# First image taken out of the per-engine batch loops, with the waits on earlier images left out of that copy

A Trainium2 kernel in raw Bass, reviewed for correctness before it was run.

## The reference

~~~python
import numpy as np
import jax
import jax.numpy as jnp
def _softmax(x, axis=-1):
    return jax.nn.softmax(x, axis=axis)
def _gelu(x):
    return jax.nn.gelu(x, approximate=True)
def _silu(x):
    return jax.nn.silu(x)
def _sigmoid(x):
    return jax.nn.sigmoid(x)
def _layernorm(x, axis=-1, eps=1e-05):
    m = jnp.mean(x, axis=axis, keepdims=True)
    v = jnp.var(x, axis=axis, keepdims=True)
    return (x - m) / jnp.sqrt(v + eps)
def _scatter_add(tgt, idx, src, axis=0):
    return tgt.at[idx].add(src)
def _segment_sum(src, seg, n):
    return jax.ops.segment_sum(src, seg, n)
kernel_name = 'mk_vit_tower_d1_tok_img512_r4_fe20cc'
def setup_inputs(seed: int=0):
    np.random.seed(seed)
    _w = jnp.asarray
    def _rec_inputs():
        import jax
        import jax.numpy as jnp
        _rk = jax.random.key(seed)
        x = -0.000477451 + 1.00034 * jax.random.normal(jax.random.fold_in(_rk, 1), (8, 32, 32, 29), jnp.float32)
        return x
    x = _rec_inputs()
    def _L0_tok_setup():
        import jax, jax.numpy as jnp
        import numpy as np
        import math
        H, W_DIM, D_MODEL, B = (32, 32, 128, 128)
        F_TOTAL = 29
        SEQ_LEN = H * W_DIM
        def make_pe(seq_len: int, d_model: int) -> jnp.ndarray:
            position = np.arange(seq_len, dtype=np.float32)[:, None]
            div_term = np.exp(np.arange(0, d_model, 2, dtype=np.float32) * (-math.log(10000.0) / d_model))
            pe = np.zeros((seq_len, d_model), dtype=np.float32)
            pe[:, 0::2] = np.sin(position * div_term)
            pe[:, 1::2] = np.cos(position * div_term)
            return jnp.asarray(pe)
        key = jax.random.key(seed)
        k1, k2 = jax.random.split(key)
        state_tensor = jax.random.normal(k1, (B, H, W_DIM, F_TOTAL), dtype=jnp.float32)
        W = jax.random.normal(k2, (F_TOTAL, D_MODEL), dtype=jnp.float32) * 0.05
        return {'state_tensor': state_tensor, 'W': W}
    _L0_tok_all = _L0_tok_setup()
    _L0_tok_in = {k: v for k, v in _L0_tok_all.items() if k in ('W',)}
    del _L0_tok_all
    def _L0_attn_setup():
        import math
        import jax, jax.numpy as jnp
        import numpy as np
        B, N_COLS, CHANNELS, NUM_HEADS = (128, 128, 128, 8)
        D_HEAD = CHANNELS // NUM_HEADS
        key = jax.random.key(seed)
        ks = jax.random.split(key, 9)
        s = 1.0 / math.sqrt(CHANNELS)
        x = jax.random.normal(ks[0], (B, N_COLS, CHANNELS), dtype=jnp.float32)
        Wq = jax.random.uniform(ks[1], (CHANNELS, CHANNELS), jnp.float32, -s, s)
        bq = jax.random.uniform(ks[2], (CHANNELS,), jnp.float32, -s, s)
        Wk = jax.random.uniform(ks[3], (CHANNELS, CHANNELS), jnp.float32, -s, s)
        bk = jax.random.uniform(ks[4], (CHANNELS,), jnp.float32, -s, s)
        Wv = jax.random.uniform(ks[5], (CHANNELS, CHANNELS), jnp.float32, -s, s)
        bv = jax.random.uniform(ks[6], (CHANNELS,), jnp.float32, -s, s)
        Wo = jax.random.uniform(ks[7], (CHANNELS, CHANNELS), jnp.float32, -s, s)
        bo = jax.random.uniform(ks[8], (CHANNELS,), jnp.float32, -s, s)
        return {'x': x, 'Wq': Wq, 'bq': bq, 'Wk': Wk, 'bk': bk, 'Wv': Wv, 'bv': bv, 'Wo': Wo, 'bo': bo}
    _L0_attn_all = _L0_attn_setup()
    _L0_attn_in = {k: v for k, v in _L0_attn_all.items() if k in ('Wq', 'bq', 'Wk', 'bk', 'Wv', 'bv', 'Wo', 'bo')}
    del _L0_attn_all
    def _L0_ffn_setup():
        import jax, jax.numpy as jnp
        import numpy as np
        B, T, C = (8, 256, 128)
        H = 256
        G, EG = (2, 4)
        E = G * EG
        K = 2
        LN_EPS = 1e-05
        def _swiglu(x):
            a, b = jnp.split(x, 2, axis=-1)
            return jax.nn.silu(a) * b
        key = jax.random.key(seed)
        ks = jax.random.split(key, 8)
        n = lambda k, shape, s: jax.random.normal(k, shape, dtype=jnp.float32) * s
        return {'x': n(ks[0], (B, T, C), 1.0), 'ln_scale': jnp.ones((C,), jnp.float32), 'ln_bias': jnp.zeros((C,), jnp.float32), 'shared_in_w': n(ks[1], (2 * H, C), 0.02), 'shared_out_w': n(ks[2], (C, H), 0.02), 'shared_out_b': jnp.zeros((C,), jnp.float32), 'expert_in_w': n(ks[3], (2 * H, C), 0.02), 'expert_out_weight': n(ks[4], (E, C, H), 0.02), 'expert_out_bias': jnp.zeros((E, C), jnp.float32), 'group_gate_w': n(ks[5], (G, C), 0.02), 'expert_gate_w': n(ks[6], (E, C), 0.02), 'group_bias': jnp.zeros((G,), jnp.float32), 'expert_bias': jnp.zeros((E,), jnp.float32)}
    _L0_ffn_all = _L0_ffn_setup()
    _L0_ffn_in = {k: v for k, v in _L0_ffn_all.items() if k in ('ln_scale', 'ln_bias', 'shared_in_w', 'shared_out_w', 'shared_out_b', 'expert_in_w', 'expert_out_weight', 'expert_out_bias', 'group_gate_w', 'expert_gate_w', 'group_bias', 'expert_bias')}
    del _L0_ffn_all
    return {'x': x, 'L0_tok_W': _L0_tok_in['W'], 'L0_attn_Wq': _L0_attn_in['Wq'], 'L0_attn_bq': _L0_attn_in['bq'], 'L0_attn_Wk': _L0_attn_in['Wk'], 'L0_attn_bk': _L0_attn_in['bk'], 'L0_attn_Wv': _L0_attn_in['Wv'], 'L0_attn_bv': _L0_attn_in['bv'], 'L0_attn_Wo': _L0_attn_in['Wo'], 'L0_attn_bo': _L0_attn_in['bo'], 'L0_ffn_ln_scale': _L0_ffn_in['ln_scale'], 'L0_ffn_ln_bias': _L0_ffn_in['ln_bias'], 'L0_ffn_shared_in_w': _L0_ffn_in['shared_in_w'], 'L0_ffn_shared_out_w': _L0_ffn_in['shared_out_w'], 'L0_ffn_shared_out_b': _L0_ffn_in['shared_out_b'], 'L0_ffn_expert_in_w': _L0_ffn_in['expert_in_w'], 'L0_ffn_expert_out_weight': _L0_ffn_in['expert_out_weight'], 'L0_ffn_expert_out_bias': _L0_ffn_in['expert_out_bias'], 'L0_ffn_group_gate_w': _L0_ffn_in['group_gate_w'], 'L0_ffn_expert_gate_w': _L0_ffn_in['expert_gate_w'], 'L0_ffn_group_bias': _L0_ffn_in['group_bias'], 'L0_ffn_expert_bias': _L0_ffn_in['expert_bias']}
def reference(x, L0_tok_W, L0_attn_Wq, L0_attn_bq, L0_attn_Wk, L0_attn_bk, L0_attn_Wv, L0_attn_bv, L0_attn_Wo, L0_attn_bo, L0_ffn_ln_scale, L0_ffn_ln_bias, L0_ffn_shared_in_w, L0_ffn_shared_out_w, L0_ffn_shared_out_b, L0_ffn_expert_in_w, L0_ffn_expert_out_weight, L0_ffn_expert_out_bias, L0_ffn_group_gate_w, L0_ffn_expert_gate_w, L0_ffn_group_bias, L0_ffn_expert_bias):
    import jax
    import jax.numpy as jnp
    def _L0_tok_ref(state_tensor, W):
        import jax, jax.numpy as jnp
        import numpy as np
        import math
        H, W_DIM, D_MODEL, B = (32, 32, 128, 128)
        F_TOTAL = 29
        SEQ_LEN = H * W_DIM
        def make_pe(seq_len: int, d_model: int) -> jnp.ndarray:
            position = np.arange(seq_len, dtype=np.float32)[:, None]
            div_term = np.exp(np.arange(0, d_model, 2, dtype=np.float32) * (-math.log(10000.0) / d_model))
            pe = np.zeros((seq_len, d_model), dtype=np.float32)
            pe[:, 0::2] = np.sin(position * div_term)
            pe[:, 1::2] = np.cos(position * div_term)
            return jnp.asarray(pe)
        b, h, w, f = state_tensor.shape
        s = h * w
        x = state_tensor.reshape(b, s, f)
        emb = jnp.einsum('bsf,fd->bsd', x, W)
        pe = make_pe(s * 2, W.shape[1])[:s]
        return emb + pe[None, :, :]
    def _L0_attn_ref(x, Wq, bq, Wk, bk, Wv, bv, Wo, bo):
        import math
        import jax, jax.numpy as jnp
        import numpy as np
        B, N_COLS, CHANNELS, NUM_HEADS = (128, 128, 128, 8)
        D_HEAD = CHANNELS // NUM_HEADS
        b, n, c = x.shape
        h, d = (NUM_HEADS, D_HEAD)
        def split_heads(t):
            return t.reshape(b, n, h, d).transpose(0, 2, 1, 3)
        Q = split_heads(x @ Wq + bq)
        K = split_heads(x @ Wk + bk)
        V = split_heads(x @ Wv + bv)
        scores = jnp.einsum('bhqd,bhkd->bhqk', Q, K)
        causal = jnp.tril(jnp.ones((n, n), dtype=jnp.float32))
        mask = (1.0 - causal) * -100000.0
        attn = jax.nn.softmax((scores + mask) / math.sqrt(d), axis=-1)
        out = jnp.einsum('bhqk,bhkd->bhqd', attn, V)
        out = out.transpose(0, 2, 1, 3).reshape(b, n, c)
        return out @ Wo + bo
    def _L0_ffn_ref(x, ln_scale, ln_bias, shared_in_w, shared_out_w, shared_out_b, expert_in_w, expert_out_weight, expert_out_bias, group_gate_w, expert_gate_w, group_bias, expert_bias):
        import jax, jax.numpy as jnp
        import numpy as np
        B, T, C = (8, 256, 128)
        H = 256
        G, EG = (2, 4)
        E = G * EG
        K = 2
        LN_EPS = 1e-05
        def _swiglu(x):
            a, b = jnp.split(x, 2, axis=-1)
            return jax.nn.silu(a) * b
        Bx, Tx, Cx = x.shape
        S = Bx * Tx
        flat = x.reshape(S, Cx)
        mu = flat.mean(-1, keepdims=True)
        var = ((flat - mu) ** 2).mean(-1, keepdims=True)
        flat = (flat - mu) * jax.lax.rsqrt(var + LN_EPS) * ln_scale + ln_bias
        h_shared = _swiglu(flat @ shared_in_w.T)
        out_shared = h_shared @ shared_out_w.T + shared_out_b
        g_logits = flat @ group_gate_w.T + group_bias
        g_idx = jnp.argmax(g_logits, axis=-1)
        e_logits = (flat @ expert_gate_w.T).reshape(S, G, EG)
        e_sel = jnp.take_along_axis(e_logits, g_idx[:, None, None], axis=1)[:, 0, :]
        e_sel = e_sel + expert_bias.reshape(G, EG)[g_idx]
        e_probs = jax.nn.softmax(e_sel, axis=-1)
        topv, topi = jax.lax.top_k(e_probs, K)
        topv = topv / (topv.sum(-1, keepdims=True) + 1e-08)
        disp = g_idx[:, None] * EG + topi
        h_expert = _swiglu(flat @ expert_in_w.T)
        rows = jnp.arange(S)[:, None]
        comb = jnp.zeros((S, E), flat.dtype).at[rows, disp].add(topv)
        cnt = jnp.zeros((S, E), flat.dtype).at[rows, disp].add(1.0)
        routed = cnt @ expert_out_bias
        for e in range(E):
            routed = routed + comb[:, e:e + 1] * (h_expert @ expert_out_weight[e].T)
        return (out_shared + routed).reshape(Bx, Tx, Cx)
    h = _L0_tok_ref(x, L0_tok_W)
    h = h + _L0_attn_ref(_layernorm(h, axis=-1), L0_attn_Wq, L0_attn_bq, L0_attn_Wk, L0_attn_bk, L0_attn_Wv, L0_attn_bv, L0_attn_Wo, L0_attn_bo)
    h = h + _L0_ffn_ref(_layernorm(h, axis=-1), L0_ffn_ln_scale, L0_ffn_ln_bias, L0_ffn_shared_in_w, L0_ffn_shared_out_w, L0_ffn_shared_out_b, L0_ffn_expert_in_w, L0_ffn_expert_out_weight, L0_ffn_expert_out_bias, L0_ffn_group_gate_w, L0_ffn_expert_gate_w, L0_ffn_group_bias, L0_ffn_expert_bias)
    return h
_drawn_inputs = setup_inputs
def setup_inputs(seed=0):
    import zlib
    import numpy as np
    out = dict(_drawn_inputs(seed))
    spreads = {'L0_ffn_ln_scale': (1.0, 0.2),
     'L0_ffn_ln_bias': (0.0, 0.1),
     'L0_ffn_shared_out_b': (0.0, 0.283),
     'L0_ffn_expert_out_bias': (0.0, 0.1),
     'L0_ffn_group_bias': (0.0, 0.1),
     'L0_ffn_expert_bias': (0.0, 0.1)}
    factors = {'L0_attn_bq': 7.963,
     'L0_attn_bk': 64.0,
     'L0_ffn_shared_in_w': 5.006,
     'L0_ffn_shared_out_w': 4.85,
     'L0_ffn_expert_in_w': 7.006,
     'L0_ffn_expert_out_weight': 7.197}
    for name, (base, spread) in spreads.items():
        noise = np.random.default_rng([zlib.crc32(name.encode()), seed]).standard_normal(out[name].shape)
        drawn = base * np.exp(spread * noise) if base else spread * noise
        out[name] = jnp.asarray(drawn.astype(out[name].dtype))
    for name, factor in factors.items():
        out[name] = (out[name] * factor).astype(out[name].dtype)
    return out
~~~

## The kernel before

This version passed the check below.

Parts that the change does not touch are left out, as marked.

~~~python
from contextlib import ExitStack
import numpy as np
import concourse.bass as bass
from concourse import mybir
F32 = mybir.dt.float32
F32R = mybir.dt.float32r
ALU = mybir.AluOpType
ACT = mybir.ActivationFunctionType
AX = mybir.AxisListType
P = 128
B, S, F = 8, 1024, 29
TILES = S // P
HALF = 512
HT = HALF // P
HEADS, DH = 8, 16
G4 = 4
HID = 256
EXPERTS, GROUPS, EG = 8, 2, 4
NGATE = GROUPS + EXPERTS
ODD = 64
STACK = ODD + 3 * DH
SHIFT = P - 2
EPS = 1e-5
MASK = -100000.0
VW = 32
UNITS = [(0, 0), (0, 1), (1, 1), (1, 0)]
SCORE_STEPS = [(u, HT * half + t, j) for u, (g, half) in enumerate(UNITS) for t in range(HT) for j in range(G4)]
PROB_STEPS = [(u, kt) for u, (g, half) in enumerate(UNITS) for kt in range(HT * (half + 1))]
NS, NP_, NU = len(SCORE_STEPS), len(PROB_STEPS), len(UNITS)
UNIT_S = NS // NU
DIAG = [k for k, (u, kt) in enumerate(PROB_STEPS) if kt >= HT * UNITS[u][1]]
LAST_OF_UNIT = {max(k for k, (u, _) in enumerate(PROB_STEPS) if u == v): v for v in range(NU)}
MAX_LAG = 3
PROB_LAG = 7
PT_SLOTS = 2
def prob_columns(k):
    u, kt = PROB_STEPS[k]
    q0 = max(0, kt * P - UNITS[u][1] * HALF)
    return q0, min(q0, HALF - 256)
def attention_order():
    order, s, k, turned = [], 0, 0, 0
    vector_t = scalar_t = 0.0
    while s < NS or k < NP_:
        if turned < NU and (s >= min(NS, UNIT_S * (turned + 1) + MAX_LAG)):
            order.append(("turn", turned))
            turned += 1
            continue
        ready = k < NP_ and s >= min(NS, UNIT_S * (PROB_STEPS[k][0] + 1) + PROB_LAG)
        if ready and (scalar_t <= vector_t or s == NS):
            order.append(("prob", k))
            scalar_t += 4 * ((HALF - prob_columns(k)[0]) / 1.2 + 51)
            k += 1
        else:
            if not ready:
                scalar_t = max(scalar_t, vector_t)
            order.append(("score", s))
            vector_t += (SCORE_STEPS[s][1] + 1) * P * 1.05 + 77
            s += 1
    return order
ATTENTION = attention_order()
FRONT = [("emb",), ("turn1", 0), ("turn1", 1), ("qk", 0), ("qk", 1), ("v",)]
TAIL = [("in", 0), ("route",), ("in", 1), ("in", 2), ("in", 3), ("in", 4), ("counts", 0), ("in", 5), ("counts", 1),
        ("in", 6), ("in", 7), ("shared", 0), ("expert", 0), ("expert", 1), ("expert", 2), ("expert", 3),
        ("shared", 1), ("expert", 4), ("expert", 5), ("expert", 6), ("expert", 7)]
WOVEN = {("in", 3): [("emb",)], ("expert", 0): [("turn1", 0), ("turn1", 1)], ("expert", 1): [("qk", 0)],
         ("expert", 2): [("qk", 1)], ("expert", 3): [("v",)]}
IN_STEPS = [(kind, c, half) for half in range(2) for kind in (1, 0) for c in range(HID // P)]
def woven_tail(with_front):
    out = []
    for st in TAIL:
        out.append((st, 0))
        if with_front:
            out += [(f, 1) for f in WOVEN.get(st, [])]
    return out
def build(nc, x_t, tok_w, pos, wq, wk, wv, wo, bq, bk, bv, bo, ln_s, ln_b, w_in, w_shared, w_expert, w_bias,
          w_gate, b_gate, out):
    with ExitStack() as ctx:
        def sb(name, shape, dt=F32):
            return ctx.enter_context(nc.sbuf_tensor(name, shape, dt))
        def sem(name):
            return ctx.enter_context(nc.semaphore(name))
        bank = [ctx.enter_context(nc.psum_tensor(f"bank{n}", [P, HALF], F32)) for n in (4, 5, 6, 7)]
        pair = [ctx.enter_context(nc.psum_tensor(f"pair{n}", [P, 2 * HALF], F32)) for n in range(2)]
# ... lines 84 to 200 left out
        CONSTS = 7
        ROUTE = 20
# ... lines 203 to 213 left out
        def _(sp):
            def load_x(i):
                sp.dma_start(x_sb[:], x_t[:, bass.ds(i * S, S)]).then_inc(x_in, 16)
            load_x(0)
            for dst, src in ((tokw_sb, tok_w), (pos_sb, pos), (wq_sb, wq), (wk_sb, wk), (bq_sb, bq), (bk_sb, bk),
                             (wv_sb, wv), (bv_sb, bv), (bo_sb, bo)):
                sp.dma_start(dst[:], src).then_inc(w_in1, 16)
            for dst, src in ((wo_sb, wo), (lns_sb, ln_s), (lnb_sb, ln_b), (win_sb, w_in), (wshared_sb, w_shared),
                             (wex_sb, w_expert), (wbias_sb, w_bias), (wgate_sb, w_gate), (bgate_sb, b_gate)):
                sp.dma_start(dst if dst is win_sb or dst is wex_sb else dst[:], src).then_inc(w_in2, 16)
            sp.wait_ge(const_made, CONSTS)
            for n in range(HEADS // 2):
                sp.dma_start(words(k_stack[SHIFT:P, n, :]), words(minus1[:])).then_inc(ones_in, 16)
            def stacks(i, more):
                sp.wait_ge(qkh_made, i * 4 + 4)
                sp.wait_ge(qkl_made, i * 4 + 4)
                if more:
                    load_x(i + 1)
                for hd in range(HEADS):
                    rows = slice(hd * DH, (hd + 1) * DH)
                    for n, (qp, kp) in enumerate(((qk_h, qk_h), (qk_h, qk_l), (qk_l, qk_h))):
                        to = slice(hd % 2 * ODD + n * DH, hd % 2 * ODD + (n + 1) * DH)
                        sp.dma_start(words(q_stack[to, hd, :]), words(qp[rows, 0, :])).then_inc(stack_in[hd // G4], 16)
                        sp.dma_start(words(k_stack[to, hd // 2, :]), words(kp[rows, 1, :])).then_inc(stack_in[hd // G4], 16)
            def maxima(i):
                for u, (g, half) in enumerate(UNITS):
                    sp.wait_ge(ml_made, i * NU + u + 1)
                    for row, part in ((SHIFT, mrow_h), (SHIFT + 1, mrow_l)):
                        for j in range(G4):
                            dst = q_stack[row:row + 1, g * G4 + j, halfs(half)].rearrange("a (t q) -> a t q", q=P)
                            sp.dma_start(words(dst), words(part[j * HT:(j + 1) * HT, u, :])).then_inc(m_in, 16)
            def stores(i):
                for half in range(2):
                    sp.wait_ge(ex_step, i * TILES * EXPERTS + (half + 1) * HT * EXPERTS)
                    sp.dma_start(out_v[i, :, tiles(half), :], acc[:, tiles(half), :]).then_inc(out_done, 16)
            stacks(0, True)
            with sp.Fori(0, B - 2) as i:
                maxima(i)
                stacks(i + 1, True)
                stores(i)
            maxima(B - 2)
            stacks(B - 1, False)
            stores(B - 2)
            maxima(B - 1)
            stores(B - 1)
            sp.wait_ge(out_done, B * 2 * 16)
        @block.tensor
        def _(pe):
            def split_mm(dst, wh, wl, xh, xl, first=True, last=True):
                nc.tensor.matmul(dst, wh, xh, start=first, stop=False)
                nc.tensor.matmul(dst, wl, xh, start=False, stop=False)
                return nc.tensor.matmul(dst, wh, xl, start=False, stop=last)
            def front(i, st):
                kind = st[0]
                if kind == "emb":
                    pe.wait_ge(x_in, (i + 1) * 16)
                    for half, dst in ((0, b6), (1, b7)):
                        for t in range(HT):
                            mm = nc.tensor.matmul(dst[:, t * P:(t + 1) * P],
                                                  x_sb[:, (half * HT + t) * P:(half * HT + t + 1) * P],
                                                  tokw_sb[:], start=True, stop=True)
                        mm.then_inc(front_mm, 1)
                if kind == "turn1":
# ... lines 277 to 289 left out
                if kind == "v":
                    for half, dst in ((0, b6), (1, b7)):
                        pe.wait_ge(front_act, i * 6 + 5 + half)
                        for t in range(HT):
                            mm = nc.tensor.matmul(dst[:, t * P:(t + 1) * P],
                                                  zt[:, (half * HT + t) * P:(half * HT + t + 1) * P],
                                                  wv_sb[:], start=True, stop=True)
                        mm.then_inc(front_mm, 1)
            def score(i, s):
                u, t, j = SCORE_STEPS[s]
                hd = UNITS[u][0] * G4 + j
                if s == 0:
                    pe.wait_ge(stack_in[0], (i + 1) * 384)
                    pe.wait_ge(ex_step, i * TILES * EXPERTS)
                if s == 2 * UNIT_S:
                    pe.wait_ge(stack_in[1], (i + 1) * 384)
                if s >= 2:
                    pe.wait_ge(s_taken, i * NS + s - 1)
                n = max(256, (t + 1) * P)
                cuts = [0, n] if n <= HALF else [0, HALF if n >= HALF + 256 else HALF - P, n]
                for a, b in zip(cuts, cuts[1:]):
                    for c, d in ([(a, b)] if a >= HALF or b <= HALF else [(a, HALF), (HALF, b)]):
                        mm = nc.tensor.matmul(pair[s % 2][:, c:d], q_stack[0:STACK, hd, t * P:(t + 1) * P],
                                              k_stack[0:STACK, hd // 2, c:d], start=True, stop=True)
                mm.then_inc(s_ready, 1)
            def turn(i, u):
                if u == 0:
                    pe.wait_ge(v_made, i * 2 + 2)
                else:
                    pe.wait_ge(ml_made, i * NU + u)
                pe.wait_ge(s_taken, i * NS + (u + 1) * UNIT_S)
                nc.tensor.transpose(b7[0:UNIT_S, 0:P], mx[:, u * UNIT_S:(u + 1) * UNIT_S], ident[:]).then_inc(m_turned, 1)
            def prob(i, k):
                u, kt = PROB_STEPS[k]
                g, half = UNITS[u]
                q0, c0 = prob_columns(k)
                if kt == 0:
                    pe.wait_ge(m_in, i * NU * 128 + (u + 1) * 128)
                if k == 0:
                    pe.wait_ge(base_made, i * 2)
                for j in range(G4):
                    p = k * G4 + j
                    if p >= 2:
                        pe.wait_ge(exp_done, i * NP_ * G4 + p - 1)
                    hd = g * G4 + j
                    nc.tensor.matmul((b4, b5)[p % 2][:, c0:HALF], k_stack[:, hd // 2, kt * P:(kt + 1) * P],
                                     q_stack[:, hd, half * HALF + c0:(half + 1) * HALF],
                                     start=True, stop=True).then_inc(st_ready, 1)
            def weigh(i, k):
                u, kt = PROB_STEPS[k]
# ... lines 340 to 342 left out
                if k in DIAG:
                    pe.wait_ge(mask_done, i * len(DIAG) + DIAG.index(k) + 1)
                if kt == 0 and u == 0:
                    pe.wait_ge(v_made, i * 2 + 2)
                if kt == 0 and u > 0:
                    pe.wait_ge(pv_taken, i * NU + u)
                for j in range(G4):
# ... lines 350 to 352 left out
                mm.then_inc(pv_done, 1)
            def attention(i):
                weighed = 0
                for what, n in ATTENTION:
                    if what == "score":
                        score(i, n)
                    elif what == "turn":
                        turn(i, n)
                    else:
                        prob(i, n)
                        if n >= 1:
                            weigh(i, n - 1)
                weigh(i, NP_ - 1)
            def post(i):
                pe.wait_ge(s_taken, (i + 1) * NS)
                for n in range(HT):
# ... lines 369 to 389 left out
                for half, dst in ((0, b4), (1, b5)):
# ... lines 391 to 393 left out
                    mm.then_inc(z2t_ready, 1)
                pe.wait_ge(h2_made, i * 2 + 2)
                pe.wait_ge(z2t_made, i * 2 + 2)
                for t in range(TILES):
                    mm = nc.tensor.matmul(b6[:, t * NGATE:(t + 1) * NGATE], z2t[:, t * P:(t + 1) * P], wgate_sb[:],
                                          start=True, stop=True)
                mm.then_inc(gl_ready, 1)
            def tail(i, st):
                kind = st[0]
                if kind == "in":
# ... lines 404 to 410 left out
                    if q >= 2:
                        pe.wait_ge(hid_made, i * 8 + q - 1)
                    for ab in range(2):
                        w0 = ex * 2 * HID + ab * HID + c * P
# ... lines 415 to 417 left out
                if kind == "counts":
# ... lines 419 to 423 left out
                    for t in range(HT):
                        mm = nc.tensor.transpose(b5[0:EXPERTS + 1, t * P:(t + 1) * P], cnt[:, half * HT + t, :], ident[:])
                    mm.then_inc(cnt_ready, 1)
                if kind == "shared":
                    half = st[1]
                    pe.wait_ge(hid_made, i * 8 + 8)
                    pe.wait_ge(cnt_taken, i * 2 + 2)
                    for t in range(HT):
                        tt = half * HT + t
                        dst = (b4, b5)[half][:, t * P:(t + 1) * P]
                        for c in range(HID // P):
                            nc.tensor.matmul(dst, hid[:, 0, c, tt * P:(tt + 1) * P], wshared_sb[:, c, :],
                                             start=(c == 0), stop=False)
                        mm = nc.tensor.matmul(dst, cnt_t[:, tt * P:(tt + 1) * P], wbias_sb[:], start=False, stop=True)
                    mm.then_inc(shared_ready, 1)
                if kind == "expert":
# ... lines 440 to 443 left out
                    if t >= 2:
                        pe.wait_ge(ex_step, (i * TILES + t - 1) * EXPERTS)
                    tok = slice(t * P, (t + 1) * P)
                    for g in range(GROUPS):
                        dst = pair[t % 2][:, g * HALF:(g + 1) * HALF]
                        w = slice(g * HALF, (g + 1) * HALF)
                        for c in range(HID // P):
                            nc.tensor.matmul(dst, hid_h[:, c, tok], wex_h[:, c, w], start=(c == 0), stop=False)
                            nc.tensor.matmul(dst, hid_h[:, c, tok], wex_l[:, c, w], start=False, stop=False)
                            mm = nc.tensor.matmul(dst, hid_l[:, c, tok], wex_h[:, c, w], start=False,
                                                  stop=(c == HID // P - 1))
                    mm.then_inc(ex_ready, 1)
            pe.wait_ge(w_in1, 9 * 16)
            pe.wait_ge(const_made, CONSTS)
            front(0, FRONT[0])
            pe.wait_ge(wsplit_qk, 4)
            for st in FRONT[1:]:
                front(0, st)
            pe.wait_ge(ones_in, HEADS // 2 * 16)
            pe.wait_ge(w_in2, 9 * 16)
            pe.wait_ge(wsplit_h, 2)
            pe.wait_ge(wsplit_l, 2)
            with pe.Fori(0, B - 1) as i:
                attention(i)
                post(i)
                for st, nxt in woven_tail(True):
                    front(i + 1, st) if nxt else tail(i, st)
            attention(B - 1)
            post(B - 1)
            for st, _ in woven_tail(False):
                tail(B - 1, st)
        @block.vector
        def _(dve):
            dve.wait_ge(w_in1, 9 * 16)
            for n, w in enumerate((wq_sb, wk_sb)):
                nc.vector.tensor_copy(wqk_h[:, n, :], w[:]).then_inc(wsplit_qk, 1)
            dve.wait_ge(wsplit_qk, 2)
            for n, w in enumerate((wq_sb, wk_sb)):
                nc.vector.tensor_tensor(wqk_l[:, n, :], w[:], wqk_h[:, n, :].bitcast(F32),
                                        ALU.subtract).then_inc(wsplit_qk, 1)
            def front(i, st):
                kind = st[0]
                if kind == "emb":
# ... lines 487 to 522 left out
            def maxima_split(i, u):
# ... lines 524 to 526 left out
                nc.vector.tensor_tensor(mrow_l[:, u, :], b7[0:UNIT_S, 0:P], mrow_h[:, u, :].bitcast(F32),
                                        ALU.subtract).then_inc(ml_made, 1)
            def attention(i):
                split = 0
                for s in range(NS + 1):
                    if split < NU and s >= min(NS, UNIT_S * (split + 1) + MAX_LAG):
                        maxima_split(i, split)
                        split += 1
# ... lines 535 to 543 left out
            def post(i):
                for n in range(HT):
                    dve.wait_ge(to_ready, i * HT + n + 1)
                    src = pair[n // 2][:, (n % 2) * HALF:(n % 2 + 1) * HALF].rearrange("p (k w) -> p k w", w=VW)
                    rc = rec[:, 2 * n:2 * n + 2, :].rearrange("p t h -> p (t h)")
                    nc.vector.reciprocal(rc, src[:, :, DH]).then_inc(rec_made, 1)
                    dve.wait_ge(rec_made, i * HT + n + 1)
                    nc.vector.tensor_tensor(an[:, 2 * n:2 * n + 2, :].rearrange("p t (h d) -> p (t h) d", d=DH),
                                            src[:, :, 0:DH], rc.unsqueeze(2).to_broadcast([P, 2 * HEADS, DH]),
                                            ALU.mult).then_inc(an_made, 1)
                dve.wait_ge(hb_made, i + 1)
                dve.wait_ge(out_done, i * 32)
                for half, src in ((0, b6), (1, b7)):
                    dve.wait_ge(o_ready, i * 2 + half + 1)
                    nc.vector.tensor_tensor(h2[:, tiles(half), :], src[:].rearrange("p (t c) -> p t c", c=P),
                                            hb[:, tiles(half), :], ALU.add).then_inc(h2_made, 1)
                for half in range(2):
                    dve.wait_ge(h2_made, i * 2 + half + 1)
                    for t in range(half * HT, (half + 1) * HT):
                        nc.vector.bn_stats(stats2[:, t, :], h2[:, t, :]).then_inc(stat2, 1)
                alone(dve, stat2, (i + 1) * TILES)
# ... lines 565 to 573 left out
            def route(i):
# ... lines 575 to 579 left out
                def outer(ap, by):
                    a = ap.unsqueeze(3 if by == "i" else 2)
                    return a.to_broadcast([P, TILES, EG, EG])
                def sq(ap):
                    return ap.rearrange("p t (i j) -> p t i j", j=EG)
                dve.wait_ge(gl_ready, i + 1)
                then(nc.vector.tensor_tensor(gl[:], b6[:, 0:TILES * NGATE].rearrange("p (t n) -> p t n", n=NGATE),
# ... lines 587 to 610 left out
                then(nc.vector.tensor_reduce(tsum[:], topp[:], AX.X, ALU.add))
                nc.vector.tensor_tensor(cnt[:, :, 0:EXPERTS].rearrange("p t (g e) -> p t g e", e=EG),
                                        top[:].unsqueeze(2).to_broadcast([P, TILES, GROUPS, EG]), gmb, ALU.mult)
                then(nc.vector.tensor_scalar(tden[:], tsum[:], 1e-8, None, ALU.add))
# ... lines 615 to 623 left out
            def tail(i, st):
                kind = st[0]
                if kind == "route":
                    route(i)
                    weights(i)
                if kind == "in":
                    q = st[1]
                    ex, c, half = IN_STEPS[q]
                    ab = pair[q % 2]
                    dve.wait_ge(tanh_done, i * 8 + q + 1)
                    dve.wait_ge(hid_made, i * 8 + q)
                    nc.vector.scalar_tensor_tensor(gate[:], th[:, q % 2, :], 1.0, ab[:, 0:HALF], ALU.add,
                                                   ALU.mult).then_inc(gate_made, 1)
                    dve.wait_ge(gate_made, i * 8 + q + 1)
                    nc.vector.scalar_tensor_tensor(hid[:, ex, c, halfs(half)], gate[:], 0.5, ab[:, HALF:2 * HALF],
                                                   ALU.mult, ALU.mult).then_inc(hid_made, 1)
                    if ex:
                        dve.wait_ge(hid_made, i * 8 + q + 1)
                        nc.vector.tensor_copy(hid_h[:, c, halfs(half)], hid[:, 1, c, halfs(half)]).then_inc(hidh_made, 1)
                if kind == "shared":
                    half = st[1]
                    dve.wait_ge(shared_ready, i * 2 + half + 1)
                    nc.vector.tensor_tensor(acc[:, tiles(half), :], (b4, b5)[half][:].rearrange("p (t c) -> p t c", c=P),
                                            h2[:, tiles(half), :], ALU.add).then_inc(base_made, 1)
                    dve.wait_ge(base_made, i * 2 + half + 1)
                if kind == "expert":
                    t = st[1]
                    dve.wait_ge(ex_ready, i * TILES + t + 1)
                    if t == 0:
                        dve.wait_ge(wsel_made, 2 * i + 2)
                    for e in range(EXPERTS):
                        n = t * EXPERTS + e
                        if e:
                            dve.wait_ge(ex_step, i * TILES * EXPERTS + n)
                        nc.vector.scalar_tensor_tensor(acc[:, t, :], pair[t % 2][:, e * P:(e + 1) * P],
                                                       comb[:, t, e // EG, e % EG:e % EG + 1], acc[:, t, :],
                                                       ALU.mult, ALU.add).then_inc(ex_step, 1)
            dve.wait_ge(const_made, CONSTS)
            for st in FRONT:
                front(0, st)
            dve.wait_ge(w_in2, 9 * 16)
            with dve.Fori(0, B - 1) as i:
                attention(i)
                post(i)
                for st, nxt in woven_tail(True):
                    front(i + 1, st) if nxt else tail(i, st)
            attention(B - 1)
            post(B - 1)
            for st, _ in woven_tail(False):
                tail(B - 1, st)
        @block.scalar
        def _(act):
            def front(i, st):
                kind = st[0]
                if kind == "turn1":
                    half = st[1]
                    act.wait_ge(front_mm, i * 10 + 3 + half)
                    nc.scalar.copy(zt[:, halfs(half)], (b6, b7)[half][:]).then_inc(front_act, 1)
                if kind == "qk":
                    half = st[1]
                    for w, src, bias in ((0, b6, bq_sb), (1, b7, bk_sb)):
                        act.wait_ge(front_mm, i * 10 + 5 + 2 * half + w)
                        nc.scalar.activation(qk[:, w, halfs(half)], src[:], ACT.Identity,
                                             bias=bias[:, 0:1]).then_inc(front_act, 1)
            def attention(i):
                taken = 0
                def take(u):
                    g, half = UNITS[u]
                    last = max(k for k, (uu, _) in enumerate(PROB_STEPS) if uu == u)
                    act.wait_ge(pv_done, i * NP_ + last + 1)
                    nc.scalar.copy(ot[:, g, halfs(half)], b6[:]).then_inc(pv_taken, 1)
                for k, (u, kt) in enumerate(PROB_STEPS):
                    q0, _ = prob_columns(k)
                    if k >= PT_SLOTS:
                        act.wait_ge(pv_done, i * NP_ + k - 1)
                    else:
                        act.wait_ge(pv_done, i * NP_)
                    for j in range(G4):
                        p = k * G4 + j
                        act.wait_ge(st_ready, i * NP_ * G4 + p + 1)
                        nc.scalar.activation(pt[:, k % PT_SLOTS, j, q0:HALF], (b4, b5)[p % 2][:, q0:HALF], ACT.Exp,
                                             scale=0.25).then_inc(exp_done, 1)
                    if kt == 0 and u > 0:
                        take(u - 1)
                take(NU - 1)
            def post(i):
                for half, src in ((0, b4), (1, b5)):
                    act.wait_ge(ant_ready, i * 2 + half + 1)
                    nc.scalar.copy(ant[:, halfs(half)], src[:]).then_inc(ant_made, 1)
                for half, src in ((0, b4), (1, b5)):
                    act.wait_ge(z2t_ready, i * 2 + half + 1)
                    nc.scalar.activation(z2t[:, halfs(half)], src[:], ACT.Identity, bias=lnb_sb[:, 0:1],
                                         scale=lns_sb[:, 0:1]).then_inc(z2t_made, 1)
            def tail(i, st):
                kind = st[0]
                if kind == "route":
                    act.wait_ge(route_step, i * ROUTE + 7)
                    nc.scalar.activation(eprob[:], esub[:], ACT.Exp).then_inc(eexp_done, 1)
                if kind == "in":
                    q = st[1]
                    act.wait_ge(in_ready, i * 8 + q + 1)
                    nc.scalar.activation(th[:, q % 2, :], pair[q % 2][:, 0:HALF], ACT.Tanh,
                                         scale=0.5).then_inc(tanh_done, 1)
                if kind == "counts":
                    half = st[1]
                    act.wait_ge(cnt_ready, i * 2 + half + 1)
                    nc.scalar.copy(cnt_t[:, halfs(half)], b5[0:EXPERTS + 1, :]).then_inc(cnt_taken, 1)
            act.wait_ge(w_in1, 9 * 16)
            for st in FRONT:
                front(0, st)
            act.wait_ge(w_in2, 9 * 16)
            nc.scalar.copy(win_h[:], win_sb).then_inc(wsplit_h, 1)
            nc.scalar.copy(wex_h[:], wex_sb).then_inc(wsplit_h, 1)
            with act.Fori(0, B - 1) as i:
                attention(i)
                post(i)
                for st, nxt in woven_tail(True):
                    front(i + 1, st) if nxt else tail(i, st)
            attention(B - 1)
            post(B - 1)
            for st, _ in woven_tail(False):
                tail(B - 1, st)
        @block.gpsimd
        def _(pool):
            zeroed = sem_zero
            nc.gpsimd.memset(ident[:], 0.0).then_inc(zeroed, 1)
            nc.gpsimd.memset(causal[:], 0.0).then_inc(zeroed, 1)
            nc.gpsimd.memset(tri[:], 1.0).then_inc(zeroed, 1)
            nc.gpsimd.memset(v[:], 0.0).then_inc(zeroed, 1)
            nc.gpsimd.memset(words(q_stack[:]), 0.0).then_inc(zeroed, 1)
            nc.gpsimd.memset(words(k_stack[:]), 0.0).then_inc(zeroed, 1)
            pool.wait_ge(zeroed, 6)
            nc.gpsimd.affine_select(out=ident[:], in_=ident[:], compare_op=ALU.not_equal, fill=1.0, base=0,
                                    pattern=[[-1, P]], channel_multiplier=1).then_inc(const_made, 1)
# ... lines 758 to 764 left out
            nc.gpsimd.memset(words(minus1[:]), -1.0).then_inc(const_made, 1)
            nc.gpsimd.memset(cnt[:, :, EXPERTS:EXPERTS + 1], 1.0).then_inc(const_made, 1)
            pool.wait_ge(const_made, CONSTS)
            pool.wait_ge(w_in1, 9 * 16)
            def front(i, st):
                kind = st[0]
                if kind == "emb":
                    alone(pool, mv_made, (i + 1) * TILES)
                    nc.gpsimd.tensor_scalar(var1[:], mv[:, :, 1], EPS, None, ALU.add).then_inc(var_made, 1)
                    pool.wait_ge(var_made, i + 1)
                    nc.gpsimd.tensor_tensor(rs1[:], var1[:], half_pow[:], ALU.pow).then_inc(rs_made, 1)
                    pool.wait_ge(h2_made, i * 2)
                    nc.gpsimd.tensor_tensor(hb[:], h[:], bo_sb[:].unsqueeze(1).to_broadcast([P, TILES, P]),
                                            ALU.add).then_inc(hb_made, 1)
                if kind == "turn1":
                    half = st[1]
                    pool.wait_ge(zth_made, i * 2 + half + 1)
                    nc.gpsimd.tensor_tensor(zt_l[:, halfs(half)], zt[:, halfs(half)], zt_h[:, halfs(half)].bitcast(F32),
                                            ALU.subtract).then_inc(ztl_made, 1)
                if kind == "qk":
                    half = st[1]
                    for w in range(2):
                        pool.wait_ge(qkh_made, i * 4 + 2 * half + w + 1)
                        nc.gpsimd.tensor_tensor(qk_l[:, w, halfs(half)], qk[:, w, halfs(half)],
                                                qk_h[:, w, halfs(half)].bitcast(F32), ALU.subtract).then_inc(qkl_made, 1)
            def attention(i):
                for n, k in enumerate(DIAG):
                    u, kt = PROB_STEPS[k]
                    q0, _ = prob_columns(k)
                    alone(pool, exp_done, i * NP_ * G4 + (k + 1) * G4)
                    d = pt[:, k % PT_SLOTS, :, q0:q0 + P]
                    nc.gpsimd.affine_select(out=d, in_=d, compare_op=ALU.is_ge, fill=0.0, base=0,
                                            pattern=[[0, G4], [1, P]], channel_multiplier=-1).then_inc(mask_done, 1)
            def post(i):
                def then(ins, n):
                    ins.then_inc(ln2_step, 1)
                    pool.wait_ge(ln2_step, i * 6 + n)
                alone(pool, mv2_made, (i + 1) * TILES)
                then(nc.gpsimd.tensor_scalar(t1[:], mv2[:, :, 1], EPS, None, ALU.add), 1)
                then(nc.gpsimd.tensor_tensor(t2[:], t1[:], half_pow[:], ALU.pow), 2)
                then(nc.gpsimd.tensor_tensor(t3[:], mv2[:, :, 1], t2[:], ALU.mult), 3)
                nc.gpsimd.tensor_tensor(t4[:], t3[:], t2[:], ALU.mult).then_inc(ln2_step, 1)
                alone(pool, ln2_step, i * 6 + 4)
                nc.gpsimd.tensor_scalar(t4e[:], t4[:], EPS, None, ALU.add).then_inc(ln2_mid, 1)
                pool.wait_ge(ln2_mid, i + 1)
                then(nc.gpsimd.tensor_tensor(t5[:], t4e[:], half_pow[:], ALU.pow), 5)
                then(nc.gpsimd.tensor_tensor(t6[:], t5[:], t2[:], ALU.mult), 6)
                for half in range(2):
                    pool.wait_ge(z2h_made, i * 2 + half + 1)
                    nc.gpsimd.tensor_tensor(z2t_l[:, halfs(half)], z2t[:, halfs(half)],
                                            z2t_h[:, halfs(half)].bitcast(F32), ALU.subtract).then_inc(z2l_made, 1)
            def tail(i, st):
                if st[0] == "in":
                    ex, c, half = IN_STEPS[st[1]]
                    if ex:
                        n = [q for q, s in enumerate(IN_STEPS) if s[0]].index(st[1])
                        pool.wait_ge(hidh_made, i * 4 + n + 1)
                        nc.gpsimd.tensor_tensor(hid_l[:, c, halfs(half)], hid[:, 1, c, halfs(half)],
                                                hid_h[:, c, halfs(half)].bitcast(F32), ALU.subtract).then_inc(hidl_made, 1)
            for st in FRONT:
                front(0, st)
            pool.wait_ge(wsplit_h, 1)
            nc.gpsimd.tensor_tensor(win_l[:], win_sb, win_h[:].bitcast(F32), ALU.subtract).then_inc(wsplit_l, 1)
            pool.wait_ge(wsplit_h, 2)
            nc.gpsimd.tensor_tensor(wex_l[:], wex_sb, wex_h[:].bitcast(F32), ALU.subtract).then_inc(wsplit_l, 1)
            with pool.Fori(0, B - 1) as i:
                attention(i)
                post(i)
                for st, nxt in woven_tail(True):
                    front(i + 1, st) if nxt else tail(i, st)
            attention(B - 1)
            post(B - 1)
            for st, _ in woven_tail(False):
                tail(B - 1, st)
def position_table():
    import math
    position = np.arange(2 * S, dtype=np.float32)[:, None]
    div_term = np.exp(np.arange(0, P, 2, dtype=np.float32) * (-math.log(10000.0) / P))
    pe = np.zeros((2 * S, P), dtype=np.float32)
    pe[:, 0::2] = np.sin(position * div_term)
    pe[:, 1::2] = np.cos(position * div_term)
    return np.ascontiguousarray(pe[:S].reshape(TILES, P, P).transpose(1, 0, 2))
def kernel(**inputs):
    import numpy as _np
    import concourse.bacc as _bacc
    from concourse import mybir as _mybir
    from concourse.bass_utils import run_bass_kernel_spmd as _run
    a = {k: _np.asarray(w) for k, w in inputs.items()}
    def rows(w):
        return _np.broadcast_to(w[None, :], (P, w.shape[0]))
    def column(w):
        return w.reshape(P, 1)
    laid = {
        "x_t": a["x"].reshape(B * S, F).T,
# ... lines 859 to 865 left out
        "w_shared": a["L0_ffn_shared_out_w"].T.reshape(HID // P, P, P).transpose(1, 0, 2),
        "w_expert": a["L0_ffn_expert_out_weight"].transpose(2, 0, 1).reshape(HID // P, P, EXPERTS * P).transpose(1, 0, 2),
        "w_bias": _np.concatenate([a["L0_ffn_expert_out_bias"], a["L0_ffn_shared_out_b"][None, :]], 0),
        "w_gate": _np.concatenate([a["L0_ffn_group_gate_w"], a["L0_ffn_expert_gate_w"]], 0).T,
# ... lines 870 to 873 left out
    for name, w in laid.items():
        w = _np.ascontiguousarray(w)
        arrays[name] = w
        args.append(nc.dram_tensor(name, w.shape, _mybir.dt.from_np(w.dtype), kind="ExternalInput").ap())
    args.append(nc.dram_tensor("out", (B, S, P), _mybir.dt.float32, kind="ExternalOutput").ap())
# ... lines 879 to 882 left out
~~~

## The change

The kernel processes eight images, and each compute engine ran images 0 to 6 in a hardware loop with the last image written out after it. This version also writes image 0 out ahead of the loop on every queue, so its semaphore targets become constants and the loop on the compute engines covers images 1 to 6. A helper `later(i)` recognises the constant first image and drops the waits that only guard buffers against a previous image. The repeated loop body becomes one function `image(i, another)` per engine.

~~~diff
--- before.py
+++ after.py
@@ -36,8 +36,10 @@
 def prob_columns(k):
     u, kt = PROB_STEPS[k]
     q0 = max(0, kt * P - UNITS[u][1] * HALF)
     return q0, min(q0, HALF - 256)
+def later(i):
+    return not (isinstance(i, int) and i == 0)
 def attention_order():
     order, s, k, turned = [], 0, 0, 0
     vector_t = scalar_t = 0.0
     while s < NS or k < NP_:
@@ -246,9 +248,12 @@
                 for half in range(2):
                     sp.wait_ge(ex_step, i * TILES * EXPERTS + (half + 1) * HT * EXPERTS)
                     sp.dma_start(out_v[i, :, tiles(half), :], acc[:, tiles(half), :]).then_inc(out_done, 16)
             stacks(0, True)
-            with sp.Fori(0, B - 2) as i:
+            maxima(0)
+            stacks(1, True)
+            stores(0)
+            with sp.Fori(1, B - 2) as i:
                 maxima(i)
                 stacks(i + 1, True)
                 stores(i)
             maxima(B - 2)
@@ -299,9 +304,10 @@
                 u, t, j = SCORE_STEPS[s]
                 hd = UNITS[u][0] * G4 + j
                 if s == 0:
                     pe.wait_ge(stack_in[0], (i + 1) * 384)
-                    pe.wait_ge(ex_step, i * TILES * EXPERTS)
+                    if later(i):
+                        pe.wait_ge(ex_step, i * TILES * EXPERTS)
                 if s == 2 * UNIT_S:
                     pe.wait_ge(stack_in[1], (i + 1) * 384)
                 if s >= 2:
                     pe.wait_ge(s_taken, i * NS + s - 1)
@@ -325,9 +331,10 @@
                 q0, c0 = prob_columns(k)
                 if kt == 0:
                     pe.wait_ge(m_in, i * NU * 128 + (u + 1) * 128)
                 if k == 0:
-                    pe.wait_ge(base_made, i * 2)
+                    if later(i):
+                        pe.wait_ge(base_made, i * 2)
                 for j in range(G4):
                     p = k * G4 + j
                     if p >= 2:
                         pe.wait_ge(exp_done, i * NP_ * G4 + p - 1)
@@ -452,8 +459,13 @@
                             nc.tensor.matmul(dst, hid_h[:, c, tok], wex_l[:, c, w], start=False, stop=False)
                             mm = nc.tensor.matmul(dst, hid_l[:, c, tok], wex_h[:, c, w], start=False,
                                                   stop=(c == HID // P - 1))
                     mm.then_inc(ex_ready, 1)
+            def image(i, another=True):
+                attention(i)
+                post(i)
+                for st, nxt in woven_tail(another):
+                    front(i + 1, st) if nxt else tail(i, st)
             pe.wait_ge(w_in1, 9 * 16)
             pe.wait_ge(const_made, CONSTS)
             front(0, FRONT[0])
             pe.wait_ge(wsplit_qk, 4)
@@ -462,17 +474,12 @@
             pe.wait_ge(ones_in, HEADS // 2 * 16)
             pe.wait_ge(w_in2, 9 * 16)
             pe.wait_ge(wsplit_h, 2)
             pe.wait_ge(wsplit_l, 2)
-            with pe.Fori(0, B - 1) as i:
-                attention(i)
-                post(i)
-                for st, nxt in woven_tail(True):
-                    front(i + 1, st) if nxt else tail(i, st)
-            attention(B - 1)
-            post(B - 1)
-            for st, _ in woven_tail(False):
-                tail(B - 1, st)
+            image(0)
+            with pe.Fori(1, B - 1) as i:
+                image(i)
+            image(B - 1, False)
         @block.vector
         def _(dve):
             dve.wait_ge(w_in1, 9 * 16)
             for n, w in enumerate((wq_sb, wk_sb)):
@@ -551,9 +558,10 @@
                     nc.vector.tensor_tensor(an[:, 2 * n:2 * n + 2, :].rearrange("p t (h d) -> p (t h) d", d=DH),
                                             src[:, :, 0:DH], rc.unsqueeze(2).to_broadcast([P, 2 * HEADS, DH]),
                                             ALU.mult).then_inc(an_made, 1)
                 dve.wait_ge(hb_made, i + 1)
-                dve.wait_ge(out_done, i * 32)
+                if later(i):
+                    dve.wait_ge(out_done, i * 32)
                 for half, src in ((0, b6), (1, b7)):
                     dve.wait_ge(o_ready, i * 2 + half + 1)
                     nc.vector.tensor_tensor(h2[:, tiles(half), :], src[:].rearrange("p (t c) -> p t c", c=P),
                                             hb[:, tiles(half), :], ALU.add).then_inc(h2_made, 1)
@@ -630,9 +638,10 @@
                     q = st[1]
                     ex, c, half = IN_STEPS[q]
                     ab = pair[q % 2]
                     dve.wait_ge(tanh_done, i * 8 + q + 1)
-                    dve.wait_ge(hid_made, i * 8 + q)
+                    if later(i) or q:
+                        dve.wait_ge(hid_made, i * 8 + q)
                     nc.vector.scalar_tensor_tensor(gate[:], th[:, q % 2, :], 1.0, ab[:, 0:HALF], ALU.add,
                                                    ALU.mult).then_inc(gate_made, 1)
                     dve.wait_ge(gate_made, i * 8 + q + 1)
                     nc.vector.scalar_tensor_tensor(hid[:, ex, c, halfs(half)], gate[:], 0.5, ab[:, HALF:2 * HALF],
@@ -657,21 +666,21 @@
                             dve.wait_ge(ex_step, i * TILES * EXPERTS + n)
                         nc.vector.scalar_tensor_tensor(acc[:, t, :], pair[t % 2][:, e * P:(e + 1) * P],
                                                        comb[:, t, e // EG, e % EG:e % EG + 1], acc[:, t, :],
                                                        ALU.mult, ALU.add).then_inc(ex_step, 1)
+            def image(i, another=True):
+                attention(i)
+                post(i)
+                for st, nxt in woven_tail(another):
+                    front(i + 1, st) if nxt else tail(i, st)
             dve.wait_ge(const_made, CONSTS)
             for st in FRONT:
                 front(0, st)
             dve.wait_ge(w_in2, 9 * 16)
-            with dve.Fori(0, B - 1) as i:
-                attention(i)
-                post(i)
-                for st, nxt in woven_tail(True):
-                    front(i + 1, st) if nxt else tail(i, st)
-            attention(B - 1)
-            post(B - 1)
-            for st, _ in woven_tail(False):
-                tail(B - 1, st)
+            image(0)
+            with dve.Fori(1, B - 1) as i:
+                image(i)
+            image(B - 1, False)
         @block.scalar
         def _(act):
             def front(i, st):
                 kind = st[0]
@@ -695,9 +704,9 @@
                 for k, (u, kt) in enumerate(PROB_STEPS):
                     q0, _ = prob_columns(k)
                     if k >= PT_SLOTS:
                         act.wait_ge(pv_done, i * NP_ + k - 1)
-                    else:
+                    elif later(i):
                         act.wait_ge(pv_done, i * NP_)
                     for j in range(G4):
                         p = k * G4 + j
                         act.wait_ge(st_ready, i * NP_ * G4 + p + 1)
@@ -727,23 +736,23 @@
                 if kind == "counts":
                     half = st[1]
                     act.wait_ge(cnt_ready, i * 2 + half + 1)
                     nc.scalar.copy(cnt_t[:, halfs(half)], b5[0:EXPERTS + 1, :]).then_inc(cnt_taken, 1)
+            def image(i, another=True):
+                attention(i)
+                post(i)
+                for st, nxt in woven_tail(another):
+                    front(i + 1, st) if nxt else tail(i, st)
             act.wait_ge(w_in1, 9 * 16)
             for st in FRONT:
                 front(0, st)
             act.wait_ge(w_in2, 9 * 16)
             nc.scalar.copy(win_h[:], win_sb).then_inc(wsplit_h, 1)
             nc.scalar.copy(wex_h[:], wex_sb).then_inc(wsplit_h, 1)
-            with act.Fori(0, B - 1) as i:
-                attention(i)
-                post(i)
-                for st, nxt in woven_tail(True):
-                    front(i + 1, st) if nxt else tail(i, st)
-            attention(B - 1)
-            post(B - 1)
-            for st, _ in woven_tail(False):
-                tail(B - 1, st)
+            image(0)
+            with act.Fori(1, B - 1) as i:
+                image(i)
+            image(B - 1, False)
         @block.gpsimd
         def _(pool):
             zeroed = sem_zero
             nc.gpsimd.memset(ident[:], 0.0).then_inc(zeroed, 1)
@@ -772,9 +781,10 @@
                     alone(pool, mv_made, (i + 1) * TILES)
                     nc.gpsimd.tensor_scalar(var1[:], mv[:, :, 1], EPS, None, ALU.add).then_inc(var_made, 1)
                     pool.wait_ge(var_made, i + 1)
                     nc.gpsimd.tensor_tensor(rs1[:], var1[:], half_pow[:], ALU.pow).then_inc(rs_made, 1)
-                    pool.wait_ge(h2_made, i * 2)
+                    if later(i):
+                        pool.wait_ge(h2_made, i * 2)
                     nc.gpsimd.tensor_tensor(hb[:], h[:], bo_sb[:].unsqueeze(1).to_broadcast([P, TILES, P]),
                                             ALU.add).then_inc(hb_made, 1)
                 if kind == "turn1":
                     half = st[1]
@@ -820,23 +830,23 @@
                         n = [q for q, s in enumerate(IN_STEPS) if s[0]].index(st[1])
                         pool.wait_ge(hidh_made, i * 4 + n + 1)
                         nc.gpsimd.tensor_tensor(hid_l[:, c, halfs(half)], hid[:, 1, c, halfs(half)],
                                                 hid_h[:, c, halfs(half)].bitcast(F32), ALU.subtract).then_inc(hidl_made, 1)
+            def image(i, another=True):
+                attention(i)
+                post(i)
+                for st, nxt in woven_tail(another):
+                    front(i + 1, st) if nxt else tail(i, st)
             for st in FRONT:
                 front(0, st)
             pool.wait_ge(wsplit_h, 1)
             nc.gpsimd.tensor_tensor(win_l[:], win_sb, win_h[:].bitcast(F32), ALU.subtract).then_inc(wsplit_l, 1)
             pool.wait_ge(wsplit_h, 2)
             nc.gpsimd.tensor_tensor(wex_l[:], wex_sb, wex_h[:].bitcast(F32), ALU.subtract).then_inc(wsplit_l, 1)
-            with pool.Fori(0, B - 1) as i:
-                attention(i)
-                post(i)
-                for st, nxt in woven_tail(True):
-                    front(i + 1, st) if nxt else tail(i, st)
-            attention(B - 1)
-            post(B - 1)
-            for st, _ in woven_tail(False):
-                tail(B - 1, st)
+            image(0)
+            with pool.Fori(1, B - 1) as i:
+                image(i)
+            image(B - 1, False)
 def position_table():
     import math
     position = np.arange(2 * S, dtype=np.float32)[:, None]
     div_term = np.exp(np.arange(0, P, 2, dtype=np.float32) * (-math.log(10000.0) / P))
~~~

## The check

The check is the build for the chip, then a run in the instruction-level simulator with its race detector on. The run must end, and the outputs must be finite and agree with the reference within bounds. The ways it can end:

A. it passes
B. a data race: two accesses to the same memory (SBUF, PSUM or DRAM) that nothing orders, a PSUM bank conflict among them
C. a semaphore race: a wait that different increments can meet, or an increment or clear that is not ordered with a wait and can change what the wait sees
D. deadlock or hang: instructions wait on each other for ever, whether the build finds the cycle, the simulator stops, or the run times out
E. NaN or inf turns up in an output or on the way
F. wrong values: finite, but they differ from the reference by more than the check allows
G. a read of memory that was never written or still holds another tile's data, or an access out of bounds
H. the build refuses the kernel: no space, an operand or instruction that the hardware rules do not allow, or a check of the builder such as low-precision accumulation
I. the chip stops the program with an error

## The review, before the run

**Trip counts.** On PE, DVE, ACT and Pool the old order was a loop over 0..6 and then image 7. The new order is `image(0)`, `Fori(1, B - 1)` for 1..6, and `image(B - 1, False)`. `image` runs the same `attention`, `post` and woven tail. `image(0)` uses `woven_tail(True)`, so it still issues `front(1, st)`; the last image uses `woven_tail(False)`.

On SP the loop was 0..5. It is now `maxima(0)`, `stacks(1, True)`, `stores(0)`, then 1..5. Loads of x are 0 from `load_x(0)`, 1 from `stacks(0, True)`, 2 from `stacks(1, True)`, and 3..7 from the loop. Each image is loaded and stored once.

**`later(i)`.** It is false only for a Python int equal to 0. The loop variable and `i + 1` are expressions, so their waits stay. The ints 1 and 7 also keep theirs.

**Dropped waits, with i = 0:**
- `pe.wait_ge(ex_step, i * TILES * EXPERTS)` has target 0.
- `pe.wait_ge(base_made, i * 2)` has target 0.
- `dve.wait_ge(out_done, i * 32)` has target 0.
- `dve.wait_ge(hid_made, i * 8 + q)` is dropped only when q is also 0; the guard `later(i) or q` keeps q = 1..7.
- `act.wait_ge(pv_done, i * NP_)` covers k = 0 and 1 only. For k >= 2 the wait of `k - 1` remains, which protects the two `pt` slots.
- `pool.wait_ge(h2_made, i * 2)` has target 0 in `front(0)`. `front(1)` still waits for 2 before overwriting `hb`.

A target of 0 is met before any increment, so none of these ordered anything.

**Ordering at the old loop entry.** The Trainium skill's VectorE page says program order alone does not make a same-engine read-after-write safe. The question is therefore whether the loop branch was the only separator between `front(0)` and `attention(0)`.
- DVE: its next visible use of data outside the score banks is `b7` in `maxima_split`, fed by PE's `turn`. For u = 0 that waits `v_made` at 2.
- PE: the first score waits `stack_in[0]` at 384, which is 24 DMAs of 16. The first `weigh` into `b6` waits `v_made` at 2.
- - ACT: `attention(0)` writes `pt` slots after `st_ready`. It reads nothing written by the preceding `win_h` and `wex_h` copies.
- Pool: the mask waits for `exp_done`. Without the zero wait, the `rs1` and `hb` instructions become adjacent, but they share no data; `h` is covered by `mv_made`.

**Hand-over from image 0 to 1.** The first score of image 1 waits `ex_step` at 64 before reusing the pair banks. Its first `prob` waits `base_made` at 2, after DVE has read `b4` and `b5`. ACT waits `pv_done` at 24. The `h2` write waits `out_done` at 32. These are the old values for trip 1.

**Counts.** NS = 64, NP_ = 24 and NU = 4 are unchanged, and each image adds the same increments. `m_in` still gains 8 DMAs × 16 = 128 per unit. No target exceeds what is produced.

**Build.** Every helper already took Python ints through image 7 and `front(0)`. Constant slices such as `out_v[i, ...]` and `bass.ds(i * S, S)` were already built. A constant zero wait was also built before, in Pool's `front(0)`, so any left in omitted lines should be accepted. SBUF and PSUM allocations do not change; only the instruction streams grow. Matmul flags, shapes, dtypes and numerics are untouched.

**Least trust.** The straight-line join between `front(0)` and `attention(0)` deserves the least trust, mainly on DVE, because parts of both bodies are omitted. A hidden dependence on the loop entry would show there, but the visible semaphores cover every shared buffer found.

Chances: A 92%, B 2%, C 1.5%, D 1.5%, E 0.3%, F 0.7%, G 0.5%, H 1.2%, I 0.3%.

Forecast: A.

## The result

The version passed the check.

## Which parts matter

Each of these was run through the same check:

- the change without its part at lines 466 to 634 (from `with pe.Fori(0, B - 1) as i:`) of the kernel before: passed the check
- the change without its part at lines 776 to 838 (from `pool.wait_ge(h2_made, i * 2)`) of the kernel before: passed the check

## Why

**The removed waits ordered nothing.** `later(i)` is false only for the Python int 0. In that copy the targets `i * TILES * EXPERTS`, `i * 2`, `i * 32` and `i * NP_` are all 0, and a wait for at least 0 passes before any increment. The first image has no predecessor whose reads could still be in flight on `acc`, `hb`, `pt` or the score banks.

**Two guards sit at waits whose target is not always zero.**
- On the Vector engine, `if later(i) or q:` keeps `hid_made` for q = 1 to 7 of image 0. This wait keeps `gate` from being rewritten before the previous step's second instruction has read it. `IN_STEPS` makes q = 0, 1, 4 and 5 the expert steps, and those end with their own `hid_made` wait at q + 1. So q = 1, 2, 5 and 6 are covered twice, and q = 3, 4 and 7 lean on the guarded wait in the visible code. Writing `if later(i):` alone would have taken it away there (not run).
- On the Scalar engine, `elif later(i):` sits under `if k >= PT_SLOTS:`. From k = 2 on, image 0 still waits for `pv_done` at k - 1. That protects the `pt` slot that step k - 2 filled. Putting `later(i)` around both branches would have taken that wait away (not run). Whether a race would have followed is open: the tensor engine issues `weigh` of step k - 2 before `prob` of step k, and `Exp` of step k also waits for the `st_ready` of that `prob`.

**Trip counts.** The four compute engines run `image(0)`, `Fori(1, B - 1)` for images 1 to 6, and `image(B - 1, False)`. That is eight bodies, seven of them with a woven front for the next image. SP runs image 0 written out, then 1 to 5, then the old ending for 6 and 7. Leaving a loop at `Fori(0, ...)` after `image(0)` would have run image 0 twice on that engine, and its increments would have outrun the other engines' targets (not run).

**Hand-over to image 1.** The loop variable is not an int, so all guarded waits stay in the loop. At i = 1 they ask for `ex_step` 64, `base_made` 2, `out_done` 32 and `pv_done` 24. Image 0 supplies 8 × 8 expert steps, two bases, two stores of 16 and 24 probability steps. `front(1)` on Pool asks for `h2_made` 2 before it rewrites `hb`. These are the values the old loop used for image 1.

**What the partial runs add.** One run put back the tensor engine's old loop together with the unconditional `out_done` and `hid_made` waits on the Vector engine, whose image 0 stayed written out. It passed. So the tensor engine in a 0-based loop works beside engines with image 0 written out, which fits an order between engines that comes from semaphore values. It also shows that constant zero waits in the written-out copy are harmless. The other run put back Pool's loop and its `h2_made` wait, and passed as well.

**What the evidence does not settle.** No run removes the `or q` half of the guard or the `pv_done` waits from k = 2 on, so whether they are needed is not tested; for `pv_done` the order of `prob` and `weigh` on the tensor engine may already give the same protection. Parts of both Vector bodies around the join of `front(0)` and `attention(0)` are not printed; the pass covers them, but their ordering lines cannot be quoted. No run shown measures time, so any gain in speed is open.

## On a chip

The pass covers this instruction order under the simulator's model; nothing shown runs it on a chip or measures its speed. The Trainium skill's "VectorE: DVE Perf Modes" page says program order does not make a same-engine read-after-write safe on silicon, so the straight-line join between `front(0)` and `attention(0)` must rest on its semaphores there too, and part of that code is not printed.

## The review in hindsight

The forecast was right. The deciding step was to put i = 0 into each guarded target and find 0, together with noticing where the target is not zero: "the guard `later(i) or q` keeps q = 1..7" and "For k >= 2 the wait of `k - 1` remains". Those were the two places where a careless guard would have taken away a wait whose target is not 0.

The count of bodies per engine and the image 1 targets (64, 2, 32, 24) narrowed the remaining risk. The partial runs agree with the reading that the engines depend on one another through semaphore values, not through the shape of their loops.

One step is thinner than it looks. The review says q = 1 to 7 keep their wait but does not say which of them need it; with `IN_STEPS` worked out, the visible code leans on it at q = 3, 4 and 7.

## What to carry to other kernels

When a first trip is written out ahead of a loop, put its index into every wait that gets dropped, and accept only those whose target is 0 for all the inner steps the guard covers; a guard on the trip alone is not enough where the target also holds an inner counter. Then count the bodies per engine and compare the second trip's targets with what the written-out trip supplies. Here the engines did not need to share a loop shape: the runs with one engine left in its old loop passed, since its semaphore values were unchanged.
